# A change to a kernel

A Trainium2 kernel in raw Bass. Each change is traced through the code before it is run; then its result is given, and at the end why.

## The inputs

From the reference program:

~~~python
kernel_name = 'mk_seq_postln_d1_jaxref_r4_1cc643'
_drawn_inputs = setup_inputs
def setup_inputs(seed: int=0):
    np.random.seed(seed)
    _w = jnp.asarray
    def _L0_attn_setup():
        import jax, jax.numpy as jnp
        import numpy as np
        B, T, C = (4, 512, 256)
        H = 16
        D = C // H
        key = jax.random.key(seed)
        k1, k2, k3, k4, k5 = jax.random.split(key, 5)
        s = 0.02
        return {'x': jax.random.normal(k1, (B, T, C), dtype=jnp.float32), 'Wqkv': jax.random.normal(k2, (C, 3 * C), dtype=jnp.float32) * s, 'bqkv': jnp.zeros((3 * C,), dtype=jnp.float32), 'Wout': jax.random.normal(k3, (C, C), dtype=jnp.float32) * s, 'bout': jnp.zeros((C,), dtype=jnp.float32)}
    _L0_attn_in = _L0_attn_setup()
    def _L0_ffn_setup():
        import jax, jax.numpy as jnp
        import numpy as np
        D_IN, D_HID = (256, 1024)
        def _ternary(key, shape):
            return jax.random.randint(key, shape, -1, 2).astype(jnp.float32)
        def _tlin(x, w, s):
            return jnp.einsum('bsi,oi->bso', x, w) * s
        key = jax.random.key(seed)
        ks = jax.random.split(key, 12)
        inv = lambda fan: 1.0 / np.sqrt(fan).astype(np.float32)
        return {'x': jax.random.normal(ks[0], (4, 512, D_IN), dtype=jnp.float32), 'w1_w': _ternary(ks[1], (D_HID, D_IN)), 'w1_s': jax.random.uniform(ks[2], (D_HID,), dtype=jnp.float32) * inv(D_IN), 'w2_w': _ternary(ks[3], (D_HID, D_IN)), 'w2_s': jax.random.uniform(ks[4], (D_HID,), dtype=jnp.float32) * inv(D_IN), 'h1_w': _ternary(ks[5], (D_HID, D_HID)), 'h1_s': jax.random.uniform(ks[6], (D_HID,), dtype=jnp.float32) * inv(D_HID), 'h2_w': _ternary(ks[7], (D_HID, D_HID)), 'h2_s': jax.random.uniform(ks[8], (D_HID,), dtype=jnp.float32) * inv(D_HID), 'w3_w': _ternary(ks[9], (D_IN, D_HID)), 'w3_s': jax.random.uniform(ks[10], (D_IN,), dtype=jnp.float32) * inv(D_HID)}
    _L0_ffn_in = _L0_ffn_setup()
    _d = {'L0_attn_x': _L0_attn_in['x'], 'L0_attn_Wqkv': _L0_attn_in['Wqkv'], 'L0_attn_bqkv': _L0_attn_in['bqkv'], 'L0_attn_Wout': _L0_attn_in['Wout'], 'L0_attn_bout': _L0_attn_in['bout'], 'L0_ffn_w1_w': _L0_ffn_in['w1_w'], 'L0_ffn_w1_s': _L0_ffn_in['w1_s'], 'L0_ffn_w2_w': _L0_ffn_in['w2_w'], 'L0_ffn_w2_s': _L0_ffn_in['w2_s'], 'L0_ffn_h1_w': _L0_ffn_in['h1_w'], 'L0_ffn_h1_s': _L0_ffn_in['h1_s'], 'L0_ffn_h2_w': _L0_ffn_in['h2_w'], 'L0_ffn_h2_s': _L0_ffn_in['h2_s'], 'L0_ffn_w3_w': _L0_ffn_in['w3_w'], 'L0_ffn_w3_s': _L0_ffn_in['w3_s']}
    _x0 = _d['L0_attn_x']
    _d['L0_attn_x'] = jax.random.normal(jax.random.fold_in(jax.random.key(seed), 1), (16, 512, 256), dtype=_x0.dtype)
    del _x0
    return _d
def setup_inputs(seed=0):
    import zlib
    import numpy as np
    out = dict(_drawn_inputs(seed))
    spreads = {'L0_attn_bqkv': (0.0, 0.1), 'L0_attn_bout': (0.0, 0.1)}
    factors = {'L0_attn_Wqkv': 4.786,
     'L0_ffn_w1_w': 8.0,
     'L0_ffn_w1_s': 8.0,
     'L0_ffn_w2_w': 8.0,
     'L0_ffn_w2_s': 8.0,
     'L0_ffn_h1_w': 8.0,
     'L0_ffn_h1_s': 8.0,
     'L0_ffn_h2_w': 8.0,
     'L0_ffn_h2_s': 8.0,
     'L0_ffn_w3_w': 8.0,
     'L0_ffn_w3_s': 8.0}
    for name, (base, spread) in spreads.items():
        noise = np.random.default_rng([zlib.crc32(name.encode()), seed]).standard_normal(out[name].shape)
        drawn = base * np.exp(spread * noise) if base else spread * noise
        out[name] = jnp.asarray(drawn.astype(out[name].dtype))
    for name, factor in factors.items():
        out[name] = (out[name] * factor).astype(out[name].dtype)
    return out
~~~

## The kernel

This version passes the check below. Parts that the changes do not touch are left out, as marked.

~~~python
from contextlib import ExitStack
import numpy as np
import concourse.bass as bass
from concourse import mybir
F32 = mybir.dt.float32
F32R = mybir.dt.float32r
BF16 = mybir.dt.bfloat16
I32 = mybir.dt.int32
ACT = mybir.ActivationFunctionType
ALU = mybir.AluOpType
AX_X = mybir.AxisListType.X
P = 128
B, T, C = 16, 512, 256
H = 16
D = C // H
HID = 1024
SCALE = float(D) ** -0.5
EPS = 1e-5
NEG = -3.0e38
PIECE = 2048
LOW_BITS = 0xFFF
CB = C // P
KB = HID // P
TB = T // P
HALF = T // 2
G = 4
NG = H // G
PAIRS = G // 2
PARTS = 3
SROWS = 4 * D
NM_ROWS = 2 * G
VW = D + 1
EXP_UNITS = [0, 4, 8, 10, 11]
MISC = 3
ORDER = """
# ... lines 36 to 79 left out
HEAD_ORDER = """
# ... lines 81 to 104 left out
FIRST_ORDER = """
max:0:1:3:0 exp:0:0:0 exp:0:0:1 table:0:Exp:0 max:0:1:3:1 exp:0:0:2 table:0:Gelu:1 y:-1:0:0 exp:0:0:3
exp:0:0:4 exp:0:0:5 exp:0:0:6 exp:0:0:7 pv:0:0:0 exp:0:0:8 max:0:1:3:2 max:0:1:3:3 exp:0:0:9 max:0:1:2:0
exp:0:0:10 max:0:1:2:1 pv:0:0:1 max:0:1:2:2 max:0:1:2:3 y:-1:0:1 y:-1:1:0 max:0:1:1:0 pv:0:0:2 pv:0:0:3
max:0:1:1:1 o_out:0:0 stack:0:2 y:-1:1:1 max:0:1:1:2 max:0:1:1:3 max:0:1:0:0 max:0:1:0:1 max:0:1:0:2
max:0:1:0:3 neg_split:0:1 ln1_stats:-1 neg_max:0:1 table:0:Exp:2 qk:0:3 load_xT:1 ln1:-1 exp:0:1:0 exp:0:1:1
max:0:2:3:0 exp:0:1:2 max:0:2:3:1 exp:0:1:3 max:0:2:3:2 x1_turn:-1:0 max:0:2:3:3 exp:0:1:4 x1_turn:-1:1
exp:0:1:5 pv:0:1:0 exp:0:1:6 exp:0:1:7 weight_flag:0
"""
def plan(order):
    def value(word):
        return int(word) if word.lstrip("-").isdigit() else word
    steps = [[value(w) for w in entry.split(":")] for entry in order.split()]
    return [(s[0], s[1], tuple(s[2:])) for s in steps]
STEPS = plan(ORDER)
HEAD = plan(HEAD_ORDER)
FIRST = plan(FIRST_ORDER)
PARTED = {"h1": 2, "h2": 2, "ffn_out": 1, "y": 1}
def bank_of(kind, off, args):
    return (kind, off, args[:PARTED[kind]]) if kind in PARTED else (kind, off, args)
def ring_banks(plan_steps):
    at, banks = 0, {}
    for kind, off, args in plan_steps:
        if kind == "den_turn":
            keys = [(kind, off, (m,)) for m in range(CB)]
        elif kind in ("qk", "v", "gu", "x1_turn", "neg_max", "bias", "weight_flag") or kind in PARTED:
            keys = [bank_of(kind, off, args)]
        else:
            keys = []
        for key in keys:
            if key not in banks:
                banks[key] = at % MISC
                at += 1
    return banks
BANKS = ring_banks(STEPS)
BANKS["weight_flag", 0, ()] = BANKS["gu", -1, (0, 0)]
HEAD_BANKS = ring_banks(HEAD)
def qk_before(half):
    first = next(n for n, s in enumerate(STEPS) if s[0] == "gu" and s[2][0] == half)
    return sum(s[0] == "qk" for s in STEPS[:first]) - sum(s[0] == "qk" and s[1] == 0 for s in STEPS)
def gated_before(g):
    at = next(n for n, s in enumerate(STEPS) if s[0] == "qk" and s[2] == (g,))
    return sum(s[0] == "ffn_hi" for s in STEPS[:at])
def steps_of(i):
    if i == 0:
        return HEAD
    steps = [s for s in STEPS if i is None or 0 <= i + s[1] < B]
    return FIRST + [s for s in steps if s not in FIRST] if i == 1 else steps
def banks_of(steps):
    return HEAD_BANKS if steps is HEAD else BANKS
def over(nc, base, name, shape, dt):
    return nc.alloc_sbuf_tensor_at(name, shape, dt, offset=base)
def build(nc, x, xT, w_qk, w_v, w_out, w_ffn, cols_in, b_out, s3, out):
    with ExitStack() as ctx:
        def sb(name, shape, dt=F32):
            return ctx.enter_context(nc.sbuf_tensor(name, shape, dt))
        def psum(name, shape):
            return ctx.enter_context(nc.psum_tensor(name, shape, F32))
        def sem(name):
            return ctx.enter_context(nc.semaphore(name))
        def dram(name, shape):
            return nc.dram_tensor(name, shape, F32, kind="Internal").ap()
        W1 = sb("W1", [P, CB, HID], F32R)
        W2 = sb("W2", [P, CB, HID], F32R)
        H1 = sb("H1", [P, KB, HID], F32R)
        H2 = sb("H2", [P, KB, HID], F32R)
        W3 = sb("W3", [P, KB, C], F32R)
        FFN = (W1, W2, H1, H2, W3)
        Wqk = sb("Wqk", [P, CB, NG, P])
        Wv = sb("Wv", [P, CB, C])
        Wout = sb("Wout", [P, CB, C])
        Qs = sb("Qs", [P, 2, PAIRS, 2, T], F32R)
        Ks = sb("Ks", [P, 2, PAIRS, T], F32R)
        Vo = sb("Vo", [P, TB, H, VW])
        o_at = nc.sbuf_base
        Osb = sb("Osb", [P, T])
        th = over(nc, o_at, "th", [P, 2, HALF], F32)
        rec = over(nc, o_at, "rec", [4 * H, T], F32R)
        dn = over(nc, o_at, "dn", [P, H * T // P], F32)
        rc = over(nc, o_at + 4 * H * T // P, "rc", [P, 2, H * T // P], F32R)
        Oc = sb("Oc", [P, CB, T])
        low_at = nc.sbuf_base
        Xhi = sb("Xhi", [P, KB, HALF], F32R)
        low = over(nc, low_at, "low_bits", [P, PIECE], I32)
        xlo_at = nc.sbuf_base
        Xlo = sb("Xlo", [P, KB, HALF], F32R)
        y_at = nc.sbuf_base
        Yhi = sb("Yhi", [P, KB, HALF], F32R)
        Ylo = sb("Ylo", [P, KB, HALF], F32R)
        x1_at = nc.sbuf_base
        x1Thi = sb("x1Thi", [P, CB, T], F32R)
        x1Tlo = sb("x1Tlo", [P, CB, T], F32R)
        full_h = sb("full_h", [P, HALF])
        Kx = over(nc, xlo_at, "Kx", [P, 2, PAIRS, T], F32R)
        Qx = over(nc, y_at, "Qx", [P, 2, PAIRS, 2, T], F32R)
        cx = over(nc, x1_at, "cx", [P, 2, 2, T], F32R)
        xz = sb("xz", [P, 2, TB, C])
        probs_a = sb("probs_a", [P, PAIRS, 2, T])
        probs_b = sb("probs_b", [P, PAIRS, 2, T - P])
        c_at = nc.sbuf_base
        c_own = sb("c", [P, 2, T], F32R)
        full_g = over(nc, c_at, "full_g", [P, 2, HALF], F32)
        xTs = sb("xTs", [P, CB, T])
        n_at = nc.sbuf_base
        nm = sb("nm", [NM_ROWS, T], F32R)
        sel = over(nc, n_at, "sel", [4 * H, CB, P], F32R)
        mask = sb("mask", [P, T], BF16)
        ident = sb("ident", [P, P], F32R)
# ... lines 213 to 216 left out
        s1_c, s2_c, sh1_c, sh2_c = (cols[:, 8 * n:8 * n + 8] for n in (1, 2, 3, 4))
# ... lines 218 to 236 left out
        PIECES = [(n, k) for n, w in enumerate(FFN) for k in range(0, w.shape[1], PIECE // w.shape[2])]
# ... lines 238 to 246 left out
        f_ready, y_ready, r_ready = map(sem, ("f_ready", "y_ready", "r_ready"))
        qk_hi, exp_done, tanh_done, x_hi, h_full = map(sem, ("qk_hi", "exp_done", "tanh_done", "x_hi", "h_full"))
        o_out, nm_done, x1_hi, v_copied = map(sem, ("o_out", "nm_done", "x1_hi", "v_copied"))
        qk_lo, m_done, m_split, gated, ffn_full, h_lo = map(sem, ("qk_lo", "m_done", "m_split", "gated", "ffn_full", "h_lo"))
        x1_lo, rc_done, o_norm, ln1, ln2 = map(sem, ("x1_lo", "rc_done", "o_norm", "ln1", "ln2"))
        mask_done, x_lo, xr_ready, ln1_pow, ln2_pow = map(sem, ("mask_done", "x_lo", "xr_ready", "ln1_pow", "ln2_pow"))
# ... lines 253 to 256 left out
        TABLES = sum(kind == "table" for kind, _, _ in STEPS)
        HEAD_TABLES = sum(kind == "table" for kind, _, _ in HEAD)
        SAVES = 16 * 4
        N_CONSTS = 10
        def need(eng, s, n):
            if not (isinstance(n, int) and n <= 0):
                eng.wait_ge(s, n)
        def held(eng):
            eng.sem_inc(passed, 1)
        def pipeline(eng, body):
            for i in (0, 1, 2):
                body(i, steps_of(i), i % 2)
            with nc.Fori(3, B - 2, 2, engines=bass.OrderedEngineSet([eng.engine]), hint_back_edge=True) as i:
                for n in range(2):
                    body(i + n, steps_of(None), (3 + n) % 2)
            for i in (B - 1, B, B + 1):
                body(i, steps_of(i), i % 2)
        def stacks(steps, off, g):
            if steps is HEAD and off == 0 and g >= 2:
                return Qx[:, g - 2], Kx[:, g - 2]
            return Qs[:, g % 2], Ks[:, g % 2]
        def stack_landed(steps, off, b, g):
            if steps is HEAD and off == 0:
                return stack_in[g], 64
            return stack_in[g % 2], (b * 2 + g // 2) * 64
        def saving(steps, off, b, g):
            if steps is HEAD and off == 0:
                return head_saved[g], SAVES
            return qk_saved, ((b - 1) * NG + g + 1) * SAVES
        def halves(steps, off, g):
            return cx[:, g - 1] if steps is HEAD and off == 0 and g in (1, 2) else c_own
        def e_of(g, kt, p):
            return (g * TB + kt) * PAIRS + p
        def unit_of(g, kt, p):
            last = EXP_UNITS[kt] + (2 * p + 1 if kt < 2 else p if kt == 2 else 0)
            return g * EXP_UNITS[-1] + last
        def heads_of(u):
            kt = next(k for k in range(TB) if u < EXP_UNITS[k + 1])
            n = u - EXP_UNITS[kt]
            return kt, ([(n // 2, n % 2)] if kt < 2 else [(n, s) for s in range(2)] if kt == 2 else
                        [(p, s) for p in range(PAIRS) for s in range(2)])
        def pairs_done(u):
            kt, heads = heads_of(u)
            return kt, [p for p, s in heads if s == 1]
        def probs_of(kt, p):
            return (probs_b if kt % 2 else probs_a)[:, p]
        HEADS = NG * TB * G
        UNITS = NG * EXP_UNITS[-1]
        def u_of(kind, half, j):
            return (2 * half + (kind == "h2")) * KB + j
        def e_cols(kt):
            return T - kt * P
        def m_cols(t):
            return (t + 1) * P
        def piece(p):
            n, k = PIECES[p]
            blocks = PIECE // FFN[n].shape[2]
            return n, slice(k, k + blocks), slice(k * P, (k + blocks) * P)
        def save_halves(queue, c, g, saved):
            q_rows, k_rows = slice(0, G * D), slice(G * D, P)
            queue.dma_start(qk_d[g, q_rows, 0], c[q_rows, 0]).then_inc(saved, 16)
            queue.dma_start(qk_d[g, q_rows, 1:3], c[q_rows]).then_inc(saved, 16)
            queue.dma_start(qk_d[g, k_rows, 0:2], c[k_rows]).then_inc(saved, 16)
            queue.dma_start(qk_d[g, k_rows, 2], c[k_rows, 0]).then_inc(saved, 16)
        block = ctx.enter_context(nc.Block())
        @block.sync
        def _(sp):
# ... lines 324 to 330 left out
            def move(i, steps, odd):
                for kind, off, a in steps:
# ... lines 333 to 347 left out
                    elif kind == "stack":
                        g, = a
                        Q, K = stacks(steps, off, g)
# ... lines 351 to 365 left out
                    elif kind == "neg_max":
                        g, = a
                        Q, _ = stacks(steps, off, g)
# ... lines 369 to 404 left out
        def _(pool):
# ... lines 406 to 409 left out
            pool.wait_ge(consts, 2)
            nc.gpsimd.memset(probs_a[2 * H:4 * H, 0, 0, 0:C], 0.0).then_inc(consts, 1)
            pool.wait_ge(consts, 3)
            nc.gpsimd.memset(minus_half, -0.5).then_inc(consts, 1)
            nc.gpsimd.memset(ones_c, 1.0).then_inc(consts, 1)
            nc.gpsimd.memset(Vo[:], 1.0).then_inc(consts, 1)
            pool.wait_ge(consts, 6)
            nc.gpsimd.affine_select(out=eye, in_=eye, compare_op=ALU.not_equal, fill=1.0, base=0,
# ... lines 418 to 425 left out
            pool.wait_ge(consts, N_CONSTS)
            nc.gpsimd.memset(Qx[:].bitcast(F32), 0.0).then_inc(pads_x, 1)
            nc.gpsimd.memset(Kx[:].bitcast(F32), 1.0).then_inc(pads_x, 1)
            pool.wait_ge(pads_x, 2)
            def work(i, steps, odd):
                for kind, off, a in steps:
# ... lines 432 to 436 left out
                            pool.wait_ge(exp_done, b * UNITS + g * EXP_UNITS[-1] + u + 1)
                            held(pool)
                        for p in pairs:
                            tri_p = probs_of(kt, p)[:, :, 0:P]
                            nc.gpsimd.affine_select(out=tri_p, in_=tri_p, compare_op=ALU.is_ge, fill=0.0, base=0,
                                                    pattern=[[0, 2], [1, P]], channel_multiplier=-1).then_inc(mask_done, 1)
                    elif kind == "ffn_hi":
                        half, j = a
                        pool.wait_ge(x_hi, b * (2 * KB) + half * KB + j + 1)
                        nc.gpsimd.tensor_tensor(Xlo[:, j], full_g[:, j % 2], Xhi[:, j].bitcast(F32),
                                                ALU.subtract).then_inc(x_lo, 1)
                    elif kind == "load_x":
                        if isinstance(b, int) and b == 0:
                            pool.wait_ge(bias_done, 1)
                        pool.wait_ge(x_in, (b + 1) * 16)
                        for t in range(TB):
                            row = xz[:, (odd + off) % 2, t]
                            add_b = nc.gpsimd.tensor_tensor(row, row, b_tot[:], ALU.add)
                        add_b.then_inc(xr_ready, 1)
                    elif kind == "ln1_stats":
                        pool.wait_ge(ln1, b * LN1 + 6)
                        nc.gpsimd.tensor_tensor(rs1, rs1, minus_half, ALU.pow).then_inc(ln1_pow, 1)
                    elif kind == "ln2":
                        half, = a
                        pool.wait_ge(ln2, b * LN2 + 6 * half + 5)
                        nc.gpsimd.tensor_tensor(rs2, rs2, minus_half[:, 0:2], ALU.pow).then_inc(ln2_pow, 1)
            pipeline(pool, work)
        @block.scalar
        def _(act):
            act.wait_ge(consts, 5)
            def work(i, steps, odd):
                BANKS = banks_of(steps)
                for kind, off, a in steps:
# ... lines 470 to 518 left out
                    elif kind == "v":
# ... lines 520 to 524 left out
                        nc.scalar.activation(
                            Vo[:, kt, :, 0:D], ring[:, BANKS[kind, off, a], 0:C].rearrange("p (h d) -> p h d", d=D),
                            ACT.Copy).then_inc(v_copied, 1)
                    elif kind == "o_out":
                        g, = a
# ... lines 530 to 533 left out
                        elif g % 2:
                            need(act, ffn_full, (b - 1) * (2 * KB) + (g + 1) // 2 * KB)
                        nc.scalar.activation(Osb[:], pO[:], ACT.Copy).then_inc(o_out, 1)
                    elif kind == "x1_turn":
                        c, = a
# ... lines 539 to 541 left out
                        need(act, gu_ready, b * (2 * KB))
                        nc.scalar.activation(x1Thi[:, c], ring[:, BANKS[kind, off, a]], ACT.Copy).then_inc(x1_hi, 1)
                    elif kind == "gu":
                        half, j = a
                        n = half * KB + j
                        act.wait_ge(gu_ready, b * (2 * KB) + n + 1)
                        need(act, ffn_full, b * (2 * KB) + n - 1)
                        if j == 0:
                            groups = (b + 1) * NG + 2 * half + 1
                            act.wait_ge(o_moved, (min(groups, B * NG) if isinstance(b, int) else groups) * 80)
                        nc.scalar.activation(th[:, j % 2], ring[:, BANKS[kind, off, a], 0:HALF], ACT.Tanh,
                                             scale=s1_c[:, j:j + 1]).then_inc(tanh_done, 1)
                    elif kind == "ffn_hi":
                        half, j = a
                        act.wait_ge(ffn_full, b * (2 * KB) + half * KB + j + 1)
                        need(act, f_ready, b * 2 + half)
                        nc.scalar.activation(Xhi[:, j], full_g[:, j % 2], ACT.Copy).then_inc(x_hi, 1)
                    elif kind == "table":
                        name, n = a
                        need(act, tables, n if isinstance(b, int) and b == 0 else HEAD_TABLES + (b - 1) * TABLES + n)
                        nc.scalar.activation(loaded, ones_c[0:1],
                                             ACT.Exp if name == "Exp" else ACT.Gelu).then_inc(tables, 1)
                    elif kind == "h_act":
                        kind, half, j = a
                        u = u_of(kind, half, j)
                        act.wait_ge(h_ready, b * 32 + u + 1)
                        need(act, h_lo, b * 32 + u)
                        src = ring[:, BANKS[kind, off, (half, j)], 0:HALF]
                        if kind == "h1":
                            hi, sc = Yhi[:, j], sh1_c[:, j:j + 1]
                        else:
                            hi, sc = Xhi[:, j], sh2_c[:, j:j + 1]
                        nc.scalar.activation(hi, src, ACT.Gelu, scale=sc)
                        nc.scalar.activation(full_h[:], src, ACT.Gelu, scale=sc).then_inc(h_full, 1)
            pipeline(act, work)
        @block.vector
        def _(dve):
            nc.vector.memset(pO[:], 0.0)
            nc.vector.memset(ring[:], 0.0).then_inc(zeroed, 1)
            nc.vector.memset(Qs[:].bitcast(F32), 0.0).then_inc(pads, 1)
            nc.vector.memset(Ks[:].bitcast(F32), 1.0).then_inc(pads, 1)
            eye = probs_a[:, 0, 1, 0:P]
            def work(i, steps, odd):
                BANKS = banks_of(steps)
                for kind, off, a in steps:
                    b = i + off
                    if kind == "columns":
# ... lines 589 to 591 left out
                        nc.vector.tensor_copy(sel[2 * H:4 * H].rearrange("h c n -> h (c n)"),
                                              probs_a[2 * H:4 * H, 0, 0, 0:C])
                        nc.vector.tensor_scalar(s1_c, s1_c, 0.5, None, ALU.mult).then_inc(cols_set, 1)
                        for c in range(CB):
                            spread = nc.vector.tensor_scalar(th[:, c, 0:P], eye, 0.0, bv_c[:, c:c + 1], ALU.mult, ALU.add)
# ... lines 597 to 600 left out
                    elif kind == "bias":
                        dve.wait_ge(rows_in, 32)
                        dve.wait_ge(bias_ready, 1)
                        nc.vector.tensor_tensor(b_tot[:], ring[:, BANKS[kind, off, a], 0:C], b_tot[:], ALU.add).then_inc(bias_done, 1)
                    elif kind == "weight_test":
                        n, blocks, _ = piece(a[0])
# ... lines 607 to 627 left out
                    elif kind == "neg_split":
# ... lines 629 to 631 left out
                        top, rest = mhl[:, :, 0:G], mhl[:, :, G:2 * G]
                        nc.vector.tensor_scalar(top, mx[:], -1.0, None, ALU.mult).then_inc(m_split, 1)
                        dve.wait_ge(m_split, 2 * (b * NG + g) + 1)
                        nc.vector.scalar_tensor_tensor(out=rest, in0=mx[:], scalar=-1.0, in1=top.bitcast(F32),
                                                       op0=ALU.mult, op1=ALU.subtract).then_inc(m_split, 1)
                    elif kind == "qk":
                        g, = a
                        c = halves(steps, off, g)
                        dve.wait_ge(qk_hi, b * NG + g + 1)
                        nc.vector.scalar_tensor_tensor(
                            out=c[:, 1], in0=ring[:, BANKS[kind, off, a]], scalar=bqk_c[:, g:g + 1],
                            in1=c[:, 0].bitcast(F32), op0=ALU.add, op1=ALU.subtract).then_inc(qk_lo, 1)
                    elif kind == "x1_turn":
                        c, = a
# ... lines 646 to 648 left out
                        nc.vector.tensor_tensor(x1Tlo[:, c], ring[:, BANKS[kind, off, a]], x1Thi[:, c].bitcast(F32),
                                                ALU.subtract).then_inc(x1_lo, 1)
                    elif kind == "gu":
                        half, j = a
# ... lines 653 to 658 left out
                        if j == 0:
                            saved = (b + 1) * NG + qk_before(half)
                            dve.wait_ge(qk_saved, (min(saved, (B - 1) * NG) if isinstance(b, int) else saved) * SAVES)
                        need(dve, x_lo, n - 1)
                        nc.vector.scalar_tensor_tensor(out=full_g[:, j % 2], in0=gate,
                                                       scalar=s2_c[:, j:j + 1], in1=th[:, j % 2],
                                                       op0=ALU.mult, op1=ALU.mult).then_inc(ffn_full, 1)
                    elif kind == "h_rest":
                        layer, half, j = a
                        u = u_of(layer, half, j)
                        dve.wait_ge(h_full, b * 32 + u + 1)
                        hi, lo = (Yhi[:, j], Ylo[:, j]) if layer == "h1" else (Xhi[:, j], Xlo[:, j])
                        nc.vector.tensor_tensor(lo, full_h[:], hi.bitcast(F32), ALU.subtract).then_inc(h_lo, 1)
                    elif kind == "rec_save":
                        dve.wait_ge(den_in, (b + 1) * 16)
                        need(dve, rec_saved, b * 16)
                        nc.vector.reciprocal(dn[:], dn[:]).then_inc(rc_done, 1)
                        dve.wait_ge(rc_done, b * 3 + 1)
                        nc.vector.tensor_copy(rc[:, 0], dn[:]).then_inc(rc_done, 1)
                        dve.wait_ge(rc_done, b * 3 + 2)
                        nc.vector.tensor_tensor(rc[:, 1], dn[:], rc[:, 0].bitcast(F32), ALU.subtract).then_inc(rc_done, 1)
                    elif kind == "den_turn":
                        for m in range(CB):
# ... lines 682 to 684 left out
                    elif kind == "y" and a[1]:
# ... lines 686 to 690 left out
                        nc.vector.tensor_tensor(two, ring[:, BANKS[bank_of(kind, off, a)]].rearrange("p (t c) -> p t c", c=C),
                                                two, ALU.add).then_inc(ln1, 1)
                        dve.wait_ge(ln1, b * LN1 + 2 * half + 1)
                        for t in (2 * half, 2 * half + 1):
                            st = nc.vector.bn_stats(st1[:, t], xr[:, t])
                        st.then_inc(ln1, 1)
                    elif kind == "ln1_stats":
                        dve.wait_ge(ln1, b * LN1 + 4)
                        held(dve)
                        for t in range(TB):
                            mv = nc.vector.bn_aggr(mv1[:, t], st1[:, t])
                        mv.then_inc(ln1, 1)
                        dve.wait_ge(ln1, b * LN1 + 5)
                        nc.vector.tensor_scalar(rs1, mv1[:, :, 1], EPS, None, ALU.add).then_inc(ln1, 1)
                    elif kind == "ln1":
                        xr = xz[:, (odd + off) % 2]
# ... lines 707 to 711 left out
                    elif kind == "ffn_out" and a[1]:
# ... lines 713 to 715 left out
                        two = xz[:, (odd + off) % 2, 2 * half:2 * half + 2]
                        dve.wait_ge(f_ready, b * 2 + half + 1)
                        for t in range(2):
                            scaled = nc.vector.tensor_tensor(f[:, t], f[:, t], s3b[:], ALU.mult)
                        scaled.then_inc(ln2, 1)
                        dve.wait_ge(ln2, at + 1)
                        nc.vector.tensor_tensor(two, f, two, ALU.add).then_inc(ln2, 1)
                    elif kind == "ln2_stats":
                        half, = a
                        at = b * LN2 + 6 * half
                        dve.wait_ge(ln2, at + 2)
                        for t in range(2):
                            st = nc.vector.bn_stats(st2[:, t], xz[:, (odd + off) % 2, 2 * half + t])
                        st.then_inc(ln2, 1)
                        dve.wait_ge(ln2, at + 3)
                        held(dve)
                        for t in range(2):
                            mv = nc.vector.bn_aggr(mv2[:, t], st2[:, t])
                        mv.then_inc(ln2, 1)
                        dve.wait_ge(ln2, at + 4)
                        nc.vector.tensor_scalar(rs2, mv2[:, :, 1], EPS, None, ALU.add).then_inc(ln2, 1)
                    elif kind == "ln2":
                        half, = a
                        dve.wait_ge(ln2_pow, b * 2 + half + 1)
                        for t in range(2):
                            out_row = xz[:, (odd + off) % 2, 2 * half + t]
                            row = nc.vector.tensor_scalar(out_row, out_row, mv2[:, t, 0:1], rs2[:, t:t + 1],
                                                          ALU.subtract, ALU.mult)
                        row.then_inc(ln2, 1)
            pipeline(dve, work)
        @block.tensor
        def _(pe):
            RELEASE = {
                "qk": lambda g: (qk_lo, NG, g + 1),
                "v": lambda kt: (v_copied, TB, kt + 1),
                "gu": lambda half, j: (ffn_full, 2 * KB, half * KB + j + 1),
                "h1": lambda half, j: (h_full, 32, u_of("h1", half, j) + 1),
                "h2": lambda half, j: (h_full, 32, u_of("h2", half, j) + 1),
                "ffn_out": lambda half: (ln2, LN2, 6 * half + 2),
                "y": lambda half: (ln1, LN1, 2 * half + 1),
                "x1_turn": lambda c: (x1_lo, CB, c + 1),
                "neg_max": lambda g: (nm_done, NG, g + 1),
                "den_turn": lambda m: (o_norm, CB, m + 1),
                "bias": lambda: (bias_done, 0, 1),
                "weight_flag": lambda: (flag_set, 0, 1),
            }
            def iteration(i, steps, odd, taken, general, ends=True):
                BANKS = banks_of(steps)
                def bank(kind, off, a, first=True):
                    n = BANKS[kind, off, a]
                    if not first:
                        return ring[:, n]
                    if n in taken:
                        last, last_off, last_a = taken[n]
                        s, per, nth = RELEASE[last](*last_a)
                        pe.wait_ge(s, (i + last_off) * per + nth)
                    taken[n] = (kind, off, a)
                    return ring[:, n]
                def parts(w, act):
                    return (w.bitcast(F32), act.bitcast(F32)) if general else (w, act)
                for kind, off, a in steps:
                    b = i + off
                    if kind == "exp":
                        g, u = a
                        kt, heads = heads_of(u)
                        n, nth = e_cols(kt), g * EXP_UNITS[-1] + u
                        Q, K = stacks(steps, off, g)
                        if u == 0:
                            pe.wait_ge(nm_in, (b * NG + g + 1) * 64)
                        need(pe, exp_done, b * UNITS + nth - 1)
                        for p in sorted({p for p, _ in heads}):
# ... lines 787 to 792 left out
                    elif kind == "max":
                        g, t, h = a
                        n = m_cols(t)
                        Q, K = stacks(steps, off, g)
                        nth = b * HEADS + (g * TB + TB - 1 - t) * G + h
                        if t == TB - 1 and h == 0:
                            pe.wait_ge(*stack_landed(steps, off, b, g))
                        need(pe, m_done, nth - 1)
                        nc.tensor.matmul(pM[:, h % 2, 0:n], Q[:, h // 2, h % 2, t * P:(t + 1) * P],
                                         K[:, h // 2, 0:n], start=True, stop=True).then_inc(m_ready, 1)
                    elif kind == "neg_max":
                        g, = a
                        pe.wait_ge(m_split, 2 * (b * NG + g + 1))
                        to = bank(kind, off, a)
                        for t in range(TB):
# ... lines 808 to 856 left out
                    elif kind == "den_turn":
                        pe.wait_ge(rec_in, (b + 1) * 16)
                        for m in range(CB):
                            to = bank(kind, off, (m,))
                            nc.tensor.matmul(to, sel[2 * H:4 * H, m], rec[2 * H:4 * H], start=True, stop=True).then_inc(r_ready, 1)
                    elif kind == "y":
                        half, t = a
                        if half == 0 and t == 0:
                            pe.wait_ge(o_norm, (b + 1) * CB)
                        to = bank(kind, off, (half,), t == 0)
                        tok = slice((2 * half + t) * P, (2 * half + t + 1) * P)
# ... lines 868 to 872 left out
                    elif kind == "x1_turn":
                        c, = a
                        pe.wait_ge(ln1, (b + 1) * LN1)
                        to = bank(kind, off, a)
                        for t in range(TB):
                            mm = nc.tensor.transpose(to[:, t * P:(t + 1) * P], xz[:, (odd + off) % 2, t, c * P:(c + 1) * P], ident[:].bitcast(F32))
                        mm.then_inc(xt_ready, 1)
                    elif kind == "gu":
                        half, j = a
                        pe.wait_ge(x1_lo, (b + 1) * CB)
                        tok = slice(half * HALF, (half + 1) * HALF)
                        to = bank(kind, off, a)
                        for n, W in enumerate((W1, W2)):
                            for c in range(CB):
                                for X in (x1Thi, x1Tlo):
                                    w, x_part = parts(W[:, c, j * P:(j + 1) * P], X[:, c, tok])
                                    mm = nc.tensor.matmul(to[:, n * HALF:(n + 1) * HALF], w, x_part,
                                                          start=(c == 0 and X is x1Thi),
                                                          stop=(c == CB - 1 and X is x1Tlo))
                        mm.then_inc(gu_ready, 1)
                    elif kind in ("h1", "h2"):
                        half, j, part = a
                        W, src = (H1, (Xhi, Xlo)) if kind == "h1" else (H2, (Yhi, Ylo))
                        s, n = (x_lo, b * (2 * KB) + (half + 1) * KB) if kind == "h1" else (h_lo, b * 32 + half * 16 + KB)
                        to = bank(kind, off, (half, j), part == 0)[:, 0:HALF]
                        for k in range(part * KB // 2, (part + 1) * KB // 2):
                            if j == 0 and k in (0, KB // 2, KB - 2, KB - 1):
                                pe.wait_ge(s, n - {0: 4, 4: 2, 6: 1, 7: 0}[k])
                            for m, X in enumerate(src):
                                w, x_part = parts(W[:, k, j * P:(j + 1) * P], X[:, k])
                                mm = nc.tensor.matmul(to, w, x_part, start=(k == 0 and m == 0),
                                                      stop=(k == KB - 1 and m == 1))
                        if part:
                            mm.then_inc(h_ready, 1)
                    elif kind == "ffn_out":
                        half, t = a
                        to = bank(kind, off, (half,), t == 0)
                        tok = slice(t * P, (t + 1) * P)
                        for k in range(KB):
                            if t == 0 and k in (0, KB // 2, KB - 1):
                                pe.wait_ge(h_lo, b * 32 + half * 16 + 2 * KB - {0: 4, 4: 1, 7: 0}[k])
                            for m, X in enumerate((Xhi, Xlo)):
                                w, x_part = parts(W3[:, k], X[:, k, tok])
                                mm = nc.tensor.matmul(to[:, t * C:(t + 1) * C], x_part, w,
                                                      start=(k == 0 and m == 0), stop=(k == KB - 1 and m == 1))
                        if t:
                            mm.then_inc(f_ready, 1)
                if ends:
                    for n, (kind, off, a) in taken.items():
                        taken[n] = (kind, off - 1, a)
            def ffn_iterations(taken, general):
                iteration(1, first[split:], 1, taken, general)
                iteration(2, steps_of(2), 0, taken, general)
                with nc.Fori(3, B - 2, 2, engines=bass.OrderedEngineSet([pe.engine]), hint_back_edge=True) as i:
                    for n in range(2):
                        iteration(i + n, steps_of(None), (3 + n) % 2, taken, general)
                for i in (B - 1, B, B + 1):
                    iteration(i, steps_of(i), i % 2, taken, general)
# ... lines 931 to 940 left out
def kernel(**inputs):
# ... lines 942 to 966 left out
    args = {n: nc.dram_tensor(f"in_{n}", v.shape, F32, kind="ExternalInput").ap() for n, v in arrays.items()}
    out = nc.dram_tensor("out_0", (B, T, C), F32, kind="ExternalOutput").ap()
# ... lines 969 to 973 left out
~~~

## The check

Each version is built for the chip and then run in the instruction-level simulator with its race detector on. The run must end, and the outputs must be finite and agree with the reference within bounds. A version can fail by a data race, a semaphore race, a deadlock, NaN or inf, wrong values, a read of memory that it has not written, or a refusal by the build. The simulator fills memory that was never written with NaN and refuses most reads of bytes that still belong to an earlier tile.

## Change 1, to the kernel above

~~~diff
--- before.py
+++ after.py
@@ -111,6 +111,37 @@
 max:0:2:3:0 exp:0:1:2 max:0:2:3:1 exp:0:1:3 max:0:2:3:2 x1_turn:-1:0 max:0:2:3:3 exp:0:1:4 x1_turn:-1:1
 exp:0:1:5 pv:0:1:0 exp:0:1:6 exp:0:1:7 weight_flag:0
 """
+TAIL_ORDER = """
+y:-1:0:0 y:-1:0:1 y:-1:1:0 y:-1:1:1 h2:-2:1:0:0 h2:-2:1:0:1 h_act:-2:h2:1:0 h_rest:-2:h2:1:0 ln1_stats:-1
+h2:-2:1:1:0 h2:-2:1:1:1 h_act:-2:h2:1:1 h_rest:-2:h2:1:1 h2:-2:1:2:0 h2:-2:1:2:1 h_act:-2:h2:1:2
+h_rest:-2:h2:1:2 ln1:-1 h2:-2:1:3:0 h2:-2:1:3:1 h_act:-2:h2:1:3 h_rest:-2:h2:1:3 h2:-2:1:4:0 h2:-2:1:4:1
+h_act:-2:h2:1:4 h_rest:-2:h2:1:4 x1_turn:-1:0 h2:-2:1:5:0 h2:-2:1:5:1 h_act:-2:h2:1:5 h_rest:-2:h2:1:5
+x1_turn:-1:1 h2:-2:1:6:0 h2:-2:1:6:1 h_act:-2:h2:1:6 h_rest:-2:h2:1:6 h2:-2:1:7:0 h2:-2:1:7:1 h_act:-2:h2:1:7
+h_rest:-2:h2:1:7 gu:-1:0:0 gu:-1:0:1 ffn_out:-2:1:0 ffn_hi:-1:0:0 ffn_out:-2:1:1 gu:-1:0:2 ffn_hi:-1:0:1
+gu:-1:0:3 ffn_hi:-1:0:2 gu:-1:0:4 ffn_hi:-1:0:3 ln2_stats:-2:1 gu:-1:0:5 ffn_hi:-1:0:4 ln2:-2:1 gu:-1:0:6
+ffn_hi:-1:0:5 gu:-1:0:7 ffn_hi:-1:0:6 gu:-1:1:0 ffn_hi:-1:0:7 gu:-1:1:1 ffn_hi:-1:1:0 gu:-1:1:2 ffn_hi:-1:1:1
+gu:-1:1:3 ffn_hi:-1:1:2 gu:-1:1:4 ffn_hi:-1:1:3 gu:-1:1:5 ffn_hi:-1:1:4 gu:-1:1:6 ffn_hi:-1:1:5 gu:-1:1:7
+ffn_hi:-1:1:6 ffn_hi:-1:1:7 h1:-1:0:0:0 h1:-1:0:0:1 h_act:-1:h1:0:0 h_rest:-1:h1:0:0 h1:-1:0:1:0 h1:-1:0:1:1
+h_act:-1:h1:0:1 h_rest:-1:h1:0:1 h1:-1:0:2:0 h1:-1:0:2:1 h_act:-1:h1:0:2 h_rest:-1:h1:0:2 h1:-1:0:3:0
+h1:-1:0:3:1 h_act:-1:h1:0:3 h_rest:-1:h1:0:3 h1:-1:0:4:0 h1:-1:0:4:1 h_act:-1:h1:0:4 h_rest:-1:h1:0:4
+h1:-1:0:5:0 h1:-1:0:5:1 h_act:-1:h1:0:5 h_rest:-1:h1:0:5 h1:-1:0:6:0 h1:-1:0:6:1 h_act:-1:h1:0:6
+h_rest:-1:h1:0:6 h1:-1:0:7:0 h1:-1:0:7:1 h_act:-1:h1:0:7 h_rest:-1:h1:0:7 h1:-1:1:0:0 h1:-1:1:0:1
+h_act:-1:h1:1:0 h_rest:-1:h1:1:0 h1:-1:1:1:0 h1:-1:1:1:1 h_act:-1:h1:1:1 h_rest:-1:h1:1:1 h1:-1:1:2:0
+h1:-1:1:2:1 h_act:-1:h1:1:2 h_rest:-1:h1:1:2 h1:-1:1:3:0 h1:-1:1:3:1 h_act:-1:h1:1:3 h_rest:-1:h1:1:3
+h1:-1:1:4:0 h1:-1:1:4:1 h_act:-1:h1:1:4 h_rest:-1:h1:1:4 h1:-1:1:5:0 h1:-1:1:5:1 h_act:-1:h1:1:5
+h_rest:-1:h1:1:5 h1:-1:1:6:0 h1:-1:1:6:1 h_act:-1:h1:1:6 h_rest:-1:h1:1:6 h1:-1:1:7:0 h1:-1:1:7:1
+h_act:-1:h1:1:7 h_rest:-1:h1:1:7 h2:-1:0:0:0 h2:-1:0:0:1 h_act:-1:h2:0:0 h_rest:-1:h2:0:0 h2:-1:0:1:0
+h2:-1:0:1:1 h_act:-1:h2:0:1 h_rest:-1:h2:0:1 h2:-1:0:2:0 h2:-1:0:2:1 h_act:-1:h2:0:2 h_rest:-1:h2:0:2
+h2:-1:0:3:0 h2:-1:0:3:1 h_act:-1:h2:0:3 h_rest:-1:h2:0:3 h2:-1:0:4:0 h2:-1:0:4:1 h_act:-1:h2:0:4
+h_rest:-1:h2:0:4 h2:-1:0:5:0 h2:-1:0:5:1 h_act:-1:h2:0:5 h_rest:-1:h2:0:5 h2:-1:0:6:0 h2:-1:0:6:1
+h_act:-1:h2:0:6 h_rest:-1:h2:0:6 h2:-1:0:7:0 h2:-1:0:7:1 h_act:-1:h2:0:7 h_rest:-1:h2:0:7 h2:-1:1:0:0
+h2:-1:1:0:1 h_act:-1:h2:1:0 h_rest:-1:h2:1:0 h2:-1:1:1:0 h2:-1:1:1:1 h_act:-1:h2:1:1 h_rest:-1:h2:1:1
+h2:-1:1:2:0 h2:-1:1:2:1 h_act:-1:h2:1:2 h_rest:-1:h2:1:2 ffn_out:-1:0:0 h2:-1:1:3:0 h2:-1:1:3:1
+h_act:-1:h2:1:3 h_rest:-1:h2:1:3 h2:-1:1:4:0 h2:-1:1:4:1 h_act:-1:h2:1:4 h_rest:-1:h2:1:4 h2:-1:1:5:0
+h2:-1:1:5:1 h_act:-1:h2:1:5 h_rest:-1:h2:1:5 h2:-1:1:6:0 h2:-1:1:6:1 h_act:-1:h2:1:6 h_rest:-1:h2:1:6
+h2:-1:1:7:0 h2:-1:1:7:1 h_act:-1:h2:1:7 h_rest:-1:h2:1:7 ffn_out:-1:0:1 ln2_stats:-1:0 ln2:-1:0 ffn_out:-1:1:0
+ffn_out:-1:1:1 ln2_stats:-1:1 ln2:-1:1
+"""
 def plan(order):
     def value(word):
         return int(word) if word.lstrip("-").isdigit() else word
@@ -119,6 +150,7 @@
 STEPS = plan(ORDER)
 HEAD = plan(HEAD_ORDER)
 FIRST = plan(FIRST_ORDER)
+TAIL = plan(TAIL_ORDER)
 PARTED = {"h1": 2, "h2": 2, "ffn_out": 1, "y": 1}
 def bank_of(kind, off, args):
     return (kind, off, args[:PARTED[kind]]) if kind in PARTED else (kind, off, args)
@@ -139,6 +171,7 @@
 BANKS = ring_banks(STEPS)
 BANKS["weight_flag", 0, ()] = BANKS["gu", -1, (0, 0)]
 HEAD_BANKS = ring_banks(HEAD)
+TAIL_BANKS = ring_banks(TAIL)
 def qk_before(half):
     first = next(n for n, s in enumerate(STEPS) if s[0] == "gu" and s[2][0] == half)
     return sum(s[0] == "qk" for s in STEPS[:first]) - sum(s[0] == "qk" and s[1] == 0 for s in STEPS)
@@ -148,10 +181,12 @@
 def steps_of(i):
     if i == 0:
         return HEAD
+    if i is not None and i >= B:
+        return TAIL if i == B else []
     steps = [s for s in STEPS if i is None or 0 <= i + s[1] < B]
     return FIRST + [s for s in steps if s not in FIRST] if i == 1 else steps
 def banks_of(steps):
-    return HEAD_BANKS if steps is HEAD else BANKS
+    return HEAD_BANKS if steps is HEAD else TAIL_BANKS if steps is TAIL else BANKS
 def over(nc, base, name, shape, dt):
     return nc.alloc_sbuf_tensor_at(name, shape, dt, offset=base)
 def build(nc, x, xT, w_qk, w_v, w_out, w_ffn, cols_in, b_out, s3, out):
@@ -173,8 +208,12 @@
         Wqk = sb("Wqk", [P, CB, NG, P])
         Wv = sb("Wv", [P, CB, C])
         Wout = sb("Wout", [P, CB, C])
+        q_at = nc.sbuf_base
         Qs = sb("Qs", [P, 2, PAIRS, 2, T], F32R)
+        k_at = nc.sbuf_base
         Ks = sb("Ks", [P, 2, PAIRS, T], F32R)
+        Xhi_t, Xlo_t = (over(nc, q_at + n * KB * HALF * 4, name, [P, KB, HALF], F32R) for n, name in enumerate(("Xhi_t", "Xlo_t")))
+        Yhi_t = over(nc, k_at, "Yhi_t", [P, KB, HALF], F32R)
         Vo = sb("Vo", [P, TB, H, VW])
         o_at = nc.sbuf_base
         Osb = sb("Osb", [P, T])
@@ -199,7 +238,9 @@
         Qx = over(nc, y_at, "Qx", [P, 2, PAIRS, 2, T], F32R)
         cx = over(nc, x1_at, "cx", [P, 2, 2, T], F32R)
         xz = sb("xz", [P, 2, TB, C])
+        p_at = nc.sbuf_base
         probs_a = sb("probs_a", [P, PAIRS, 2, T])
+        Ylo_t = over(nc, p_at, "Ylo_t", [P, KB, HALF], F32R)
         probs_b = sb("probs_b", [P, PAIRS, 2, T - P])
         c_at = nc.sbuf_base
         c_own = sb("c", [P, 2, T], F32R)
@@ -302,8 +343,13 @@
             return (probs_b if kt % 2 else probs_a)[:, p]
         HEADS = NG * TB * G
         UNITS = NG * EXP_UNITS[-1]
-        def u_of(kind, half, j):
-            return (2 * half + (kind == "h2")) * KB + j
+        def is_last(b):
+            return isinstance(b, int) and b == B - 1
+        def u_of(b, kind, half, j):
+            second = kind == "h2"
+            return ((half + 2 * second) if is_last(b) else (2 * half + second)) * KB + j
+        def operands(b, half):
+            return (Xhi_t, Xlo_t, Yhi_t, Ylo_t) if is_last(b) and half == 0 else (Xhi, Xlo, Yhi, Ylo)
         def e_cols(kt):
             return T - kt * P
         def m_cols(t):
@@ -443,7 +489,8 @@
                     elif kind == "ffn_hi":
                         half, j = a
                         pool.wait_ge(x_hi, b * (2 * KB) + half * KB + j + 1)
-                        nc.gpsimd.tensor_tensor(Xlo[:, j], full_g[:, j % 2], Xhi[:, j].bitcast(F32),
+                        hi, lo, _, _ = operands(b, half)
+                        nc.gpsimd.tensor_tensor(lo[:, j], full_g[:, j % 2], hi[:, j].bitcast(F32),
                                                 ALU.subtract).then_inc(x_lo, 1)
                     elif kind == "load_x":
                         if isinstance(b, int) and b == 0:
@@ -554,8 +601,11 @@
                     elif kind == "ffn_hi":
                         half, j = a
                         act.wait_ge(ffn_full, b * (2 * KB) + half * KB + j + 1)
-                        need(act, f_ready, b * 2 + half)
-                        nc.scalar.activation(Xhi[:, j], full_g[:, j % 2], ACT.Copy).then_inc(x_hi, 1)
+                        if not is_last(b):
+                            need(act, f_ready, b * 2 + half)
+                        elif half:
+                            act.wait_ge(f_ready, b * 2)
+                        nc.scalar.activation(operands(b, half)[0][:, j], full_g[:, j % 2], ACT.Copy).then_inc(x_hi, 1)
                     elif kind == "table":
                         name, n = a
                         need(act, tables, n if isinstance(b, int) and b == 0 else HEAD_TABLES + (b - 1) * TABLES + n)
@@ -563,14 +613,14 @@
                                              ACT.Exp if name == "Exp" else ACT.Gelu).then_inc(tables, 1)
                     elif kind == "h_act":
                         kind, half, j = a
-                        u = u_of(kind, half, j)
+                        u = u_of(b, kind, half, j)
                         act.wait_ge(h_ready, b * 32 + u + 1)
                         need(act, h_lo, b * 32 + u)
                         src = ring[:, BANKS[kind, off, (half, j)], 0:HALF]
                         if kind == "h1":
-                            hi, sc = Yhi[:, j], sh1_c[:, j:j + 1]
+                            hi, sc = operands(b, half)[2][:, j], sh1_c[:, j:j + 1]
                         else:
-                            hi, sc = Xhi[:, j], sh2_c[:, j:j + 1]
+                            hi, sc = operands(b, half)[0][:, j], sh2_c[:, j:j + 1]
                         nc.scalar.activation(hi, src, ACT.Gelu, scale=sc)
                         nc.scalar.activation(full_h[:], src, ACT.Gelu, scale=sc).then_inc(h_full, 1)
             pipeline(act, work)
@@ -665,10 +715,10 @@
                                                        op0=ALU.mult, op1=ALU.mult).then_inc(ffn_full, 1)
                     elif kind == "h_rest":
                         layer, half, j = a
-                        u = u_of(layer, half, j)
+                        u = u_of(b, layer, half, j)
                         dve.wait_ge(h_full, b * 32 + u + 1)
-                        hi, lo = (Yhi[:, j], Ylo[:, j]) if layer == "h1" else (Xhi[:, j], Xlo[:, j])
-                        nc.vector.tensor_tensor(lo, full_h[:], hi.bitcast(F32), ALU.subtract).then_inc(h_lo, 1)
+                        hi, lo = operands(b, half)[2:] if layer == "h1" else operands(b, half)[:2]
+                        nc.vector.tensor_tensor(lo[:, j], full_h[:], hi[:, j].bitcast(F32), ALU.subtract).then_inc(h_lo, 1)
                     elif kind == "rec_save":
                         dve.wait_ge(den_in, (b + 1) * 16)
                         need(dve, rec_saved, b * 16)
@@ -749,8 +799,6 @@
                 "qk": lambda g: (qk_lo, NG, g + 1),
                 "v": lambda kt: (v_copied, TB, kt + 1),
                 "gu": lambda half, j: (ffn_full, 2 * KB, half * KB + j + 1),
-                "h1": lambda half, j: (h_full, 32, u_of("h1", half, j) + 1),
-                "h2": lambda half, j: (h_full, 32, u_of("h2", half, j) + 1),
                 "ffn_out": lambda half: (ln2, LN2, 6 * half + 2),
                 "y": lambda half: (ln1, LN1, 2 * half + 1),
                 "x1_turn": lambda c: (x1_lo, CB, c + 1),
@@ -767,8 +815,11 @@
                         return ring[:, n]
                     if n in taken:
                         last, last_off, last_a = taken[n]
-                        s, per, nth = RELEASE[last](*last_a)
-                        pe.wait_ge(s, (i + last_off) * per + nth)
+                        if last in ("h1", "h2"):
+                            pe.wait_ge(h_full, (i + last_off) * 32 + u_of(i + last_off, last, *last_a) + 1)
+                        else:
+                            s, per, nth = RELEASE[last](*last_a)
+                            pe.wait_ge(s, (i + last_off) * per + nth)
                     taken[n] = (kind, off, a)
                     return ring[:, n]
                 def parts(w, act):
@@ -892,8 +943,9 @@
                         mm.then_inc(gu_ready, 1)
                     elif kind in ("h1", "h2"):
                         half, j, part = a
-                        W, src = (H1, (Xhi, Xlo)) if kind == "h1" else (H2, (Yhi, Ylo))
-                        s, n = (x_lo, b * (2 * KB) + (half + 1) * KB) if kind == "h1" else (h_lo, b * 32 + half * 16 + KB)
+                        W, src = (H1, operands(b, half)[:2]) if kind == "h1" else (H2, operands(b, half)[2:])
+                        s, n = ((x_lo, b * (2 * KB) + (half + 1) * KB) if kind == "h1" else
+                                (h_lo, b * 32 + u_of(b, "h1", half, KB - 1) + 1))
                         to = bank(kind, off, (half, j), part == 0)[:, 0:HALF]
                         for k in range(part * KB // 2, (part + 1) * KB // 2):
                             if j == 0 and k in (0, KB // 2, KB - 2, KB - 1):
@@ -910,8 +962,8 @@
                         tok = slice(t * P, (t + 1) * P)
                         for k in range(KB):
                             if t == 0 and k in (0, KB // 2, KB - 1):
-                                pe.wait_ge(h_lo, b * 32 + half * 16 + 2 * KB - {0: 4, 4: 1, 7: 0}[k])
-                            for m, X in enumerate((Xhi, Xlo)):
+                                pe.wait_ge(h_lo, b * 32 + u_of(b, "h2", half, KB - 1) + 1 - {0: 4, 4: 1, 7: 0}[k])
+                            for m, X in enumerate(operands(b, half)[:2]):
                                 w, x_part = parts(W3[:, k], X[:, k, tok])
                                 mm = nc.tensor.matmul(to[:, t * C:(t + 1) * C], x_part, w,
                                                       start=(k == 0 and m == 0), stop=(k == KB - 1 and m == 1))
~~~

### Trace

**1. The diff, in order.**
- `TAIL_ORDER`, `TAIL`, `TAIL_BANKS`: a new step list with its own ring-bank map (`MISC = 3` banks).
- `steps_of`: i = B (16) returns `TAIL`; i = B+1 returns an empty list. `banks_of` picks `TAIL_BANKS`.
- `Xhi_t`, `Xlo_t` lie over `Qs`, `Yhi_t` over `Ks`, `Ylo_t` over `probs_a`.
- `is_last`, `u_of(b, ...)`, `operands(b, half)`: for b = 15 the order is h1 half 0, h1 half 1, h2 half 0, h2 half 1, and half 0 uses the overlays.
- Pool and ACT `ffn_hi`, ACT `h_act`, DVE `h_rest`: new operands; ACT's `f_ready` wait changes for b = 15.
- `RELEASE`: the h1/h2 entries become an explicit `h_full` wait in `bank`.
- PE `h1`, `h2`, `ffn_out`: new operands and `h_lo` thresholds.

**2. Do the overlays fit?** `Qs` is 2·2·2·512·4 = 16384 bytes per partition. `Xhi_t` is 8·256·4 = 8192 at `q_at`, and `Xlo_t` fills the next 8192. `Ks` is 2·2·512·4 = 8192, equal to `Yhi_t`. `probs_a` is 2·2·512·4 = 8192, equal to `Ylo_t`. They fit exactly, and no SBUF is added. The dtype is F32R, the same as the tensors they replace.

**3. Can a late reader of `Qs`, `Ks` or `probs_a` meet the new writes?** The first write to `Xhi_t` is ACT's `ffn_hi` for b = 15, half 0, after `act.wait_ge(ffn_full, b * (2 * KB) + half * KB + j + 1)`, which is 241. That increment comes from DVE's `gu`, which depends on `gu_ready` from PE matmuls in iteration 16. The exp, max and pv matmuls of b = 15 precede these in PE order. The Trainium skill's TensorE page says matmuls start and complete in program order, so the old reads have ended. DMA writes into `Qs`/`Ks` landed before `stack_landed` and `nm_in` let those matmuls run. The `pv` lines are left out; their wait for the masks cannot be checked. Within what is printed, this is closed.

**4. Does dropping the `f_ready` wait for half 0 free something too early?** The old wait kept `Xhi` until `ffn_out` of b = 14, half 1, had read it. Half 0 of b = 15 now writes `Xhi_t`, so the wait has no object. Half 1 writes `Xhi` after `act.wait_ge(f_ready, b * 2)` = 30, meaning both halves of batches 0 to 14 are done. Pool's write of `Xlo` follows `x_hi`. That holds.

**5. Do the counts of `h_ready`, `h_full` and `h_lo` match the new order?** For b = 15, `u_of` gives h1 half 0: 0..7, h1 half 1: 8..15, h2 half 0: 16..23, h2 half 1: 24..31. `TAIL_ORDER` lists h1:0, h1:1, h2:0, h2:1. PE's h2 wait is `b * 32 + u_of(b, "h1", half, KB - 1) + 1`: 488 for half 0 and 496 for half 1. PE's `ffn_out` wait for half 0 at k = 7 is 480 + 24 = 504, the end of h2 half 0. For b = 14 the old formula returns: h2 half 1 gives 24..31. All agree.

**6. Early tail: can DVE, ACT and Pool circle?** PE runs gu 0 and gu 1, then both parts of `ffn_out:-2:1`. DVE runs gu 0, gu 1, `ffn_out`, gu 2; gu 2 needs x_lo for item 0. ACT's ffn_hi 0 precedes ACT's gu 2 and needs only `ffn_full` 241. Pool then delivers `x_lo`. No circle there. Between `ffn_out:-2:1:0` and `ffn_out:-2:1:1` stands only `ffn_hi`, which takes no ring bank.

**7. Are parted groups kept whole while the ring turns?** `ring_banks` gives every new key the bank `at % 3`, with `ffn_out` and `y` keyed by half and h1/h2 by (half, j). Counting new keys in `TAIL_ORDER`: y takes 2 and h2:-2 takes 8, with 2 x1_turn among them, so 0..11. gu 0, gu 1 are 12, 13; `ffn_out:-2:1` is 14; the other 14 gu are 15..28. The 16 h1 keys are 29..44; h2:-1 half 0 is 45..52; h2:-1:1:0, 1 and 2 are 53, 54, 55. Then comes the passage

`h2:-1:1:2:1 ... ffn_out:-1:0:0 h2:-1:1:3:0`

So `ffn_out` half 0 is key 56, bank 2. h2:1:3 is 57, bank 0; h2:1:4 is 58, bank 1; h2:1:5 is 59, bank 2 again. The other part, `ffn_out:-1:0:1`, appears only after h2:-1:1:7 and its h_act and h_rest.

The question is what PE does at h2:1:5. `bank(kind, off, (half, j), part == 0)` runs with first true. `n = 2` is in `taken`, which holds ("ffn_out", -1, (0,)) set by `bank(kind, off, (half,), t == 0)`. No other key took bank 2 in between. `last` is not h1 or h2, so the else branch runs: `"ffn_out": lambda half: (ln2, LN2, 6 * half + 2)`, giving `pe.wait_ge(ln2, 15 * LN2 + 2)`.

**8. Who can raise `ln2` that far?** Per half, `ln2` gets six increments: scaled, add, bn_stats, bn_aggr, the EPS add, the last row. So a batch gives 12; the line that sets `LN2` is not shown, but 12 is the count the waits require. Batches 0 to 14 give 180; PE needs 182. Increments 181 and 182 come from DVE's `ffn_out` with `a[1]` = 1, after `dve.wait_ge(f_ready, b * 2 + half + 1)` = 31. `f_ready` is raised only by `if t: mm.then_inc(f_ready, 1)`, so its 31st increment belongs to `ffn_out:-1:0:1`.

That instruction is behind h2:1:5, 1:6 and 1:7 in the same PE stream. PE waits for `ln2`, DVE's second increment waits for `f_ready`, and `f_ready` waits for PE. DVE itself stops even earlier, at h_rest of h2:1:5, since ACT's h_act needs `h_ready` from the blocked PE. The circle is closed.

**9. Does some other path avoid it?** `steps_of(B)` returns `TAIL` itself, so `steps is TAIL` selects `TAIL_BANKS`. `general` changes only bitcasts in `parts`, so both copies of the PE program contain the wait. Nothing else in the printed code increments `f_ready` or `ln2`. The other parted pairs are adjacent as far as ring keys go, y:-1:0:0/1, y:-1:1:0/1 and ffn_out:-1:1:0/1 among them.

**10. Weighing.** Overlays, counts and the altered `f_ready` wait trace clean in the printed lines. The stretch `ffn_out:-1:0:0` ... `ffn_out:-1:0:1` spans five bank takes on a ring of three. The third of them waits for a release that only the later part can cause. This depends on no timing, so it should occur on every schedule, in iteration 16, after h2:-1:1:4. The forecast is a deadlock.

Verdict before the run: it deadlocks (chance of passing: 3 in 100).

### Result

The version deadlocked.

~~~text
DeadlockException: Deadlock detected!
simulate(): machine quiescent with 50 timeline(s) still parked — deadlock:
  core 0 I-1999: parked on SemWait { wait: SyncWait { sync_type: semaphore, id: 177, ant_name: Some("ln2"), wait_mode: sem_ge_imm, wait_value: Some(185), wait_reg: None }, receive_overhead_ns: 35 }
  core 0 I-24081: parked on SemWait { wait: SyncWait { sync_type: semaphore, id: 177, ant_name: Some("ln2"), wait_mode: sem_ge_imm, wait_value: Some(182), wait_reg: None }, receive_overhead_ns: 29 }
~~~

## Trying a fix

Steps 7 and 8 found this fault. The `ln2` wait for 182 is PE's release wait at `h2:-1:1:5:0`; the wait for 185 matches Pool's `ln2` step, 15 * 12 + 5. Joining `ffn_out:-1:0:1` to `ffn_out:-1:0:0` lets DVE supply 182.

~~~diff
--- before.py
+++ after.py
@@ -137,8 +137,8 @@
 h_act:-1:h2:0:6 h_rest:-1:h2:0:6 h2:-1:0:7:0 h2:-1:0:7:1 h_act:-1:h2:0:7 h_rest:-1:h2:0:7 h2:-1:1:0:0
 h2:-1:1:0:1 h_act:-1:h2:1:0 h_rest:-1:h2:1:0 h2:-1:1:1:0 h2:-1:1:1:1 h_act:-1:h2:1:1 h_rest:-1:h2:1:1
-h2:-1:1:2:0 h2:-1:1:2:1 h_act:-1:h2:1:2 h_rest:-1:h2:1:2 ffn_out:-1:0:0 h2:-1:1:3:0 h2:-1:1:3:1
+h2:-1:1:2:0 h2:-1:1:2:1 h_act:-1:h2:1:2 h_rest:-1:h2:1:2 ffn_out:-1:0:0 ffn_out:-1:0:1 h2:-1:1:3:0 h2:-1:1:3:1
 h_act:-1:h2:1:3 h_rest:-1:h2:1:3 h2:-1:1:4:0 h2:-1:1:4:1 h_act:-1:h2:1:4 h_rest:-1:h2:1:4 h2:-1:1:5:0
 h2:-1:1:5:1 h_act:-1:h2:1:5 h_rest:-1:h2:1:5 h2:-1:1:6:0 h2:-1:1:6:1 h_act:-1:h2:1:6 h_rest:-1:h2:1:6
-h2:-1:1:7:0 h2:-1:1:7:1 h_act:-1:h2:1:7 h_rest:-1:h2:1:7 ffn_out:-1:0:1 ln2_stats:-1:0 ln2:-1:0 ffn_out:-1:1:0
+h2:-1:1:7:0 h2:-1:1:7:1 h_act:-1:h2:1:7 h_rest:-1:h2:1:7 ln2_stats:-1:0 ln2:-1:0 ffn_out:-1:1:0
 ffn_out:-1:1:1 ln2_stats:-1:1 ln2:-1:1
 """
~~~

Both parts now run before `h2:-1:1:5:0`. They need `h_lo` 504, which DVE reaches at h2 half 0, so `f_ready` reaches 31 and DVE raises `ln2` to 182 before its next `h_rest`. The ring keys keep their banks. What remains open is the left-out sync code on the tail and the reuse of `Qs`, `Ks` and `probs_a`, whose late races the deadlock may have hidden. A pass is likely. Chance of passing: 86 in 100.

The patched version passed the check.

The run confirms that joining both parts of `ffn_out` half 0 removes the circle; the patched version was not run on a chip. The patch cures the fault. It keeps the overlays, the new `f_ready` wait and the early place of `ffn_out:-1:0:0`, and gives up only the late place of `ffn_out:-1:0:1`. The races that the forecast left open did not show. No other printed pair in `TAIL_ORDER` needs mending.

## Why change 1 failed

The rule comes from the code: a ring bank is retaken only after its last taker's release, and a parted group is released only after its later part. So fewer than three new ring keys may stand between the two parts on a ring of three banks.

The same `bank` wait stands in the kernel before the change, and its order likely protected it, though `ORDER` is left out.

A chip would hang too (not run): the waits are real semaphores, and the Trainium skill's page on debugging hangs names unsatisfiable waits as a cause.

The trace in hindsight. The forecast of a deadlock was right, and steps 7 and 8 decided it; their key counts and thresholds hold on a recount.

The message's numbers settle `LN2` = 12, which step 8 inferred. Step 3 rested on the left-out `pv` lines. Step 9's "both copies of the PE program" rested partly on left-out lines choosing `general`. The patched version keeps the overlays and the changed `f_ready` wait, so the check found no fault there.

To carry over. When a step order is rewritten over a ring of PSUM banks, count the bank takes between the first and last part of every multi-part group; with three banks, a third take in between waits on a release that the group's own later part must cause.
